# A change to a kernel

A Trainium2 kernel in Tile. Each change is traced through the code before it is run; then its result is given, and at the end why.

## The kernel

This version passes the check below. Parts that the changes do not touch are left out, as marked.

~~~python
from contextlib import ExitStack
import concourse.bass as bass
import concourse.tile as tile
from concourse import mybir
from concourse.masks import make_identity
from concourse._compat import with_exitstack
FP = mybir.dt.float32
BF = mybir.dt.bfloat16
I32 = mybir.dt.int32
AF = mybir.ActivationFunctionType
ALU = mybir.AluOpType
AX = mybir.AxisListType
PSUM = bass.MemoryType.PSUM
P = 128
LN_EPS = 1e-5
ATT_EPS = 1e-7
RMS_EPS = 1e-5
NEG = -1.0e30
LOW = -3.0e38
ET = mybir.EngineType
@with_exitstack
def kernel_body(
    ctx: ExitStack,
    tc: tile.TileContext,
    x: bass.AP,
    W: bass.AP,
    Wi: bass.AP,
    Wf: bass.AP,
    Wg: bass.AP,
    conv_i: bass.AP,
    conv_f: bass.AP,
    g_norm: bass.AP,
    Wo: bass.AP,
    gate_w: bass.AP,
    expert_bias: bass.AP,
    w1: bass.AP,
    w2: bass.AP,
    w3: bass.AP,
    out: bass.AP,
):
    nc = tc.nc
    B, T, C = x.shape
    NB = T // P
    NH = W.shape[0] - 3 * C
    HS = C // NH
    HV = HS + 1
    NG = NH // 4
    NE, _, HID = w1.shape
    CK = conv_i.shape[1]
    FCH = [(f, min(P, HID - f)) for f in range(0, HID, P)]
    f0l = FCH[-1][0]
    HT = B // 2 * NB
    NS = (2 * HT * P + NE * (P - 1)) // P
    assert T == 4 * P and C == P and HS == 8
    const = ctx.enter_context(tc.tile_pool(name="const", bufs=1))
    resid = ctx.enter_context(tc.tile_pool(name="resid", bufs=B))
    lnp = ctx.enter_context(tc.tile_pool(name="ln", bufs=1))
    rp = ctx.enter_context(tc.tile_pool(name="route", bufs=1))
    ps_r = ctx.enter_context(tc.tile_pool(name="ps_r", bufs=3, space=PSUM))
    ps_1 = ctx.enter_context(tc.tile_pool(name="ps_1", bufs=1, space=PSUM))
    wnat = const.tile([P, 4, C], FP, tag="wnat", name="wnat")
    xs = []
    for b in range(B):
        xb = resid.tile([P, NB, C], FP, tag="x", name=f"x0_{b}")
        nc.sync.dma_start(out=xb, in_=x[b].rearrange("(n p) c -> p n c", p=P))
        xs.append(xb)
        if b == 0:
            nc.sync.dma_start(
                out=wnat[:, 0:3, :], in_=W[0 : 3 * C, :].rearrange("(k p) c -> p k c", p=P)
            )
            nc.sync.dma_start(out=wnat[:NH, 3, :], in_=W[3 * C : 3 * C + NH, :])
    gnat = const.tile([NE, C], FP, tag="gnat", name="gnat")
    bias8 = const.tile([P, NE], FP, tag="bias8", name="bias8")
    w13 = const.tile([P, NE, 2, HID], FP, tag="w13", name="w13")
    w2s = const.tile([P, NE, len(FCH), C], FP, tag="w2s", name="w2s")
    hw = const.tile([P, 4, C], FP, tag="hw", name="hw")
    cw = const.tile([P, 2, CK], FP, tag="cw", name="cw")
    gn = const.tile([P, 1], FP, tag="gn", name="gn")
    zero = const.tile([P, C], FP, tag="zero", name="zero")
    xg = [tc.dram_tile([NS * P, C], FP, name=f"xg_{q}") for q in range(2)]
    yg = [tc.dram_tile([NS * P, C], FP, name=f"yg_{q}") for q in range(2)]
    def later_loads():
        nc.sync.dma_start(out=gnat, in_=gate_w)
        nc.sync.dma_start(out=bias8, in_=expert_bias.partition_broadcast(P))
        nc.sync.dma_start(out=cw[:, 0, :], in_=conv_i)
        nc.sync.dma_start(out=cw[:, 1, :], in_=conv_f)
        nc.sync.dma_start(out=gn, in_=g_norm.unsqueeze(1))
        for k, w in enumerate((Wi, Wf, Wg, Wo)):
            nc.sync.dma_start(out=hw[:, k, :], in_=w)
        nc.sync.dma_start(out=w13[:, :, 0, :], in_=w1.rearrange("e c f -> c e f"))
        nc.sync.dma_start(out=w13[:, :, 1, :], in_=w3.rearrange("e c f -> c e f"))
        for k, (f0, fn) in enumerate(FCH):
            nc.sync.dma_start(
                out=w2s[:fn, :, k, :], in_=w2[:, f0 : f0 + fn, :].rearrange("e f c -> f e c")
            )
    def clear(q):
        nc.sync.dma_start(
            out=xg[q].rearrange("(n p) c -> p n c", p=P),
            in_=zero.unsqueeze(1).to_broadcast([P, NS, C]),
        )
    ident = const.tile([P, P], FP, tag="ident", name="ident")
    make_identity(nc, ident)
    ones = const.tile([P, P], FP, tag="ones", name="ones")
    nc.gpsimd.memset(ones, 1.0)
    upto = const.tile([P, P], FP, tag="upto", name="upto")
    nc.gpsimd.affine_select(
        out=upto, in_=ones, pattern=[[1, P]], compare_op=ALU.is_ge, fill=0.0,
        base=0, channel_multiplier=-1,
    )
    after = const.tile([P, P], FP, tag="after", name="after")
    nc.gpsimd.affine_select(
        out=after, in_=ones, pattern=[[-1, P]], compare_op=ALU.is_gt, fill=0.0,
        base=0, channel_multiplier=1,
    )
    negm = const.tile([P, P], FP, tag="negm", name="negm")
    negm4 = const.tile([P, 4, P], BF, tag="negm4", name="negm4")
    identb = const.tile([P, P], BF, tag="identb", name="identb")
    nc.vector.tensor_copy(identb, ident)
    mhalf = const.tile([P, 1], FP, tag="mhalf", name="mhalf")
    nc.vector.memset(mhalf, -0.5)
    aeps = const.tile([P, 1], FP, tag="aeps", name="aeps")
    nc.vector.memset(aeps, ATT_EPS)
    upto_b = const.tile([P, P], BF, tag="upto_b", name="upto_b")
    nc.vector.tensor_tensor(upto_b, upto, ident, ALU.subtract)
    ones_b = const.tile([P, P], BF, tag="ones_b", name="ones_b")
    nc.gpsimd.memset(ones_b, 1.0)
    kidx = const.tile([P, HT], FP, tag="kidx", name="kidx")
    jidx = const.tile([P, NS], FP, tag="jidx", name="jidx")
    nc.gpsimd.iota(
        kidx, pattern=[[P, HT]], base=0, channel_multiplier=0,
        allow_small_or_imprecise_dtypes=True,
    )
    nc.gpsimd.iota(
        jidx, pattern=[[1, NS]], base=0, channel_multiplier=0,
        allow_small_or_imprecise_dtypes=True,
    )
    nc.gpsimd.memset(w2s[HID - f0l :, :, len(FCH) - 1, :], 0.0)
    nc.gpsimd.memset(zero, 0.0)
    eidx = const.tile([P, NE], FP, tag="eidx", name="eidx")
    for e in range(NE):
        nc.gpsimd.memset(eidx[:, e : e + 1], float(e - NE))
    END = object()
    def ring(nm):
        return ps_r.tile([P, 2, T], FP, tag="r", name=nm)
    def run(stream):
        for _ in stream:
            pass
    def chain(*streams):
        for s in streams:
            yield from s
    def both(*streams):
        streams = list(streams)
        while streams:
            streams = [s for s in streams if next(s, END) is not END]
            yield
    def skip(n):
        for _ in range(n):
            yield
    def normed(xb, dst, nm):
        st = lnp.tile([P, NB, nc.vector.BN_STATS_DIM], FP, tag="st", name=f"st_{nm}", bufs=2)
        mv = lnp.tile([P, NB, nc.vector.BN_AGGR_DIM], FP, tag="mv", name=f"mv_{nm}", bufs=2)
        for n in range(NB):
            nc.vector.bn_stats(st[:, n, :], xb[:, n, :])
        for n in range(NB):
            nc.vector.bn_aggr(mv[:, n, :], st[:, n, :])
        rs = lnp.tile([P, NB], FP, tag="rs", name=f"rs_{nm}", bufs=2)
        nc.gpsimd.tensor_scalar(rs, mv[:, :, 1], LN_EPS, None, ALU.add)
        nc.gpsimd.tensor_tensor(rs, rs, mhalf[:, 0:1].to_broadcast([P, NB]), ALU.pow)
        yield
        for n in range(NB):
            nc.vector.tensor_scalar(
                dst[:, n, :], xb[:, n, :], mv[:, n, 0:1], rs[:, n : n + 1],
                ALU.subtract, ALU.mult,
            )
        yield
    def turned(dst, xn, nm):
        ps = ring(f"ps_{nm}")[:, 0, :]
        for n in range(NB):
            nc.tensor.transpose(ps[:, n * P : (n + 1) * P], xn[:, n, :], ident)
        nc.scalar.copy(dst, ps)
    def busy(ps, n):
        for _ in range(n):
            nc.tensor.matmul(
                ps, ident, ident.unsqueeze(1).to_broadcast([P, ps.shape[1] // P, P]),
                start=True, stop=True,
            )
    gT = const.tile([P, NE], FP, tag="gT", name="gT")
    hsel = const.tile([P, NG], FP, tag="hsel", name="hsel")
    wT = const.tile([P, 4, P], FP, tag="wT", name="wT")
    wfk = const.tile([P, CK, C], FP, tag="wfk", name="wfk")
    def weights():
        pw = ring("pw")
        p4 = pw[:, 0, :].rearrange("p (k c) -> p k c", k=4)
        for k in range(3):
            nc.tensor.transpose(p4[:, k, :], wnat[:, k, :], ident)
        nc.tensor.transpose(p4[:, 3, :NH], wnat[:NH, 3, :], ident[:NH, :NH])
        nc.scalar.copy(wT[:, 0:3, :], p4[:, 0:3, :])
        nc.scalar.copy(wT[:, 3, :NH], p4[:, 3, :NH])
        nc.vector.tensor_reduce(
            hsel, ident.rearrange("p (j g d) -> p g j d", g=NG, d=HS), AX.XY, ALU.add
        )
    def later_weights():
        pw = ring("pw2")
        nc.tensor.transpose(pw[:, 0, 0:NE], gnat, ident[:NE, :NE])
        nc.vector.tensor_copy(gT, pw[:, 0, 0:NE])
        dg = rp.tile([P, CK, C], FP, tag="xn", name="dg")
        nc.gpsimd.tensor_tensor(
            dg, ident.unsqueeze(1).to_broadcast([P, CK, C]),
            cw[:, 1, :].unsqueeze(2).to_broadcast([P, CK, C]), ALU.mult,
        )
        yield
        pc = ring("pc")[:, 0, :]
        nc.tensor.matmul(pc, ones, dg, start=True, stop=True)
        nc.vector.tensor_tensor(
            wfk, pc.rearrange("p (k c) -> p k c", k=CK),
            hw[:, 1, :].unsqueeze(1).to_broadcast([P, CK, C]), ALU.mult,
        )
        yield
    def attention(first_half_done):
        ctx_a = ExitStack()
        ap1 = ctx_a.enter_context(tc.tile_pool(name="a1", bufs=1))
        ap2 = ctx_a.enter_context(tc.tile_pool(name="a2", bufs=2))
        od = ps_1.tile([P, T], FP, tag="od", name="od")
        oo = ps_1.tile([P, T], FP, tag="oo", name="oo")
        spare, oo = oo[:, (NB - 1) * P :], oo[:, 0 : (NB - 1) * P]
        gst = []
        for k in range(2):
            gs = ap1.tile([P, 4, T], BF, tag=f"gs{k}", name=f"gs{k}")
            gt = ap1.tile([P, 4, T], BF, tag=f"gt{k}", name=f"gt{k}")
            gst.append((gs, gt))
        def clear_gst(k, eng):
            for t, w in zip(gst[k], (1.0019378662109375, -1.0058441162109375)):
                eng.memset(t.rearrange("p j t -> p (j t)").bitcast(FP), w)
        clear_gst(0, nc.vector)
        pairs = [(i, j) for j in range(NB - 1) for i in range(j + 1, NB)]
        NF = NB - 1
        made = {}
        def gates(b):
            xn = ap1.tile([P, NB, C], FP, tag="xn", name=f"xn_a{b}")
# ... lines 240 to 242 left out
            xnT = ap1.tile([P, T], FP, tag="xnT", name=f"xnT_{b}")
# ... lines 244 to 256 left out
            lq = ap1.tile([P, NB * NH], FP, tag="lq", name=f"lq_{b}")
            rneg = ap1.tile([P, NB * NH], FP, tag="rneg", name=f"rneg_{b}")
# ... lines 259 to 262 left out
            v = ap2.tile([P, NB, NH, HV], FP, tag="v", name=f"v_{b}", bufs=3)
# ... lines 264 to 273 left out
            qT = ap2.tile([P, T], FP, tag="qT", name=f"qT_{b}", bufs=3)
            nc.scalar.copy(qT, pp[:, 0, :])
            yield
            kf = ap2.tile([P, T], FP, tag="kf", name=f"kf_{b}", bufs=3)
# ... lines 278 to 285 left out
            G3 = ap1.tile([P, 3, NB * NH], BF, tag="G3", name=f"G3_{b}")
            rest = ap1.tile([P, NB * NH], FP, tag="rest", name=f"rest_{b}")
# ... lines 288 to 298 left out
            ab = ap2.tile([P, NF * NH + n1 + n2], FP, tag="ab", name=f"ab_{b}", bufs=3)
# ... lines 300 to 304 left out
            GT = ap1.tile([NB * NH, 3, P], BF, tag="GT", name=f"GT_{b}")
# ... lines 306 to 319 left out
            yb = ap2.tile([P, NB, NH, HV], FP, tag="yb", name=f"yb_{b}", bufs=3)
            o = ap2.tile([P, len(pairs), NH, HV], FP, tag="vo", name=f"vo_{b}", bufs=3)
# ... lines 322 to 335 left out
        def absolute(dst, src):
            nc.vector.tensor_scalar(
                dst.bitcast(I32), src.bitcast(I32), 0x7FFFFFFF, None, ALU.bitwise_and
            )
        ROUND = (
# ... lines 341 to 344 left out
        AT = {(t, 0): (0, t * P) for t in range(NB)}
        AT.update({(1, 1): (1, 0), (2, 1): (1, P), (3, 1): (1, 2 * P), (3, 3): (1, 3 * P)})
        AT.update({(2, 2): (2, 0), (3, 2): (2, P)})
        def keys(b, g):
            kT = ap2.tile([P, T], FP, tag="kT", name=f"kT_{b}_{g}")
            nc.gpsimd.tensor_scalar(kT, made[b][1], hsel[:, g : g + 1], None, ALU.mult)
            return kT
# ... lines 352 to 367 left out
        def scores(b, g, qT, kT, rnd):
# ... lines 369 to 379 left out
            for pair in range(2):
                pa = ap2.tile([P, 2, n], FP, tag=f"p{rnd}{pair}", name=f"p_{b}_{g}_{rnd}_{pair}")
# ... lines 382 to 384 left out
        def squared(pas):
            for pa in pas:
                nc.scalar.activation(pa, pa, AF.Square, bias=aeps)
        def faded(pas, rnd, dec):
            for pair, pa in enumerate(pas):
                hs = slice(2 * pair, 2 * pair + 2)
                if rnd == 1:
                    d = pa.rearrange("p u (k c) -> p u k c", c=P)[:, :, 0::3, :]
                    e = dec[:, 1::2, hs, :].rearrange("p k u c -> p u k c")
                else:
                    d, e = pa[:, :, 0:P], dec[:, rnd, hs, :]
                nc.gpsimd.tensor_tensor(d, d, e, ALU.mult)
# ... lines 397 to 413 left out
        def sums(b, g):
            oos = ap2.tile([P, (NB - 1) * P], FP, tag="oos", name=f"oos_{b}_{g}")
            nc.vector.tensor_copy(oos, oo)
            ods = ap2.tile([P, T], FP, tag="ods", name=f"ods_{b}_{g}")
            nc.scalar.copy(ods, od)
            return oos, ods
        def outputs(b, g, ab, yb, oos, ods):
# ... lines 421 to 426 left out
            yo = ap1.tile([P, NB - 1, 4, HV], FP, tag="yo", name=f"yo_{b}_{g}")
# ... lines 428 to 434 left out
        def finish(b, yb):
            rc = ap1.tile([P, NB * NH], FP, tag="rc", name=f"rc_{b}")
# ... lines 437 to 448 left out
        NST = len(steps)
        kts, decs, got = {}, {}, {}
# ... lines 451 to 465 left out
        def point(n, k):
            for b, st in enumerate(ahead):
                if NG * (b - 1) - 3 <= n < NG * max(b, 1) and (b < 2 or k % 2):
                    next(st, None)
            if k % 2 == 0:
                for st in ends:
                    next(st, None)
            if n > 2 * NG + 2 or (n, k) == (2 * NG + 2, 3):
                next(second, None)
        def decays(n):
            decs[n] = ap2.tile([P, NB, 4, P], FP, tag="dec", name=f"dec_{n}")
            for half in range(2):
                decay(*steps[n], half, decs[n])
        for n in range(NST + 2):
            on, prev = n < NST, 0 <= n - 1 < NST
            b, g = steps[min(n, NST - 1)]
            if n + 1 < NST:
                kts[n + 1] = keys(*steps[n + 1])
            tiles = got[n] = {}
            if on:
                tiles[0] = scores(b, g, made[b][0], kts[n], 0)
                squared(tiles[0])
            if prev:
                vb, vg = steps[n - 1]
                v, o = made[vb][2:4]
                values(vg, v, o, got[n - 1], ((0, 0), (1, 0), (2, 0), (1, 1), (2, 1)))
            point(n, 0)
            if on:
# ... lines 494 to 498 left out
            if prev:
                values(vg, v, o, got[n - 1], ((3, 0), (3, 1), (3, 2)))
            point(n, 1)
            if on:
                tiles[2] = scores(b, g, made[b][0], kts[n], 2)
            if prev:
                values(vg, v, o, got[n - 1], ((2, 2), (3, 3)))
                busy(spare, 2)
                copied = sums(vb, vg)
# ... lines 508 to 514 left out
            if n >= 2:
                tb, tg = steps[n - 2]
                outputs(tb, tg, *made[tb][4:6], *last)
                if tg == NG - 1:
                    ends.append(finish(tb, made[tb][5]))
            if prev:
                last = copied
            point(n, 3)
            if n == NG:
                run(later_weights())
                second = first_half_done()
                clear(0)
                clear(1)
        for st in ends:
            run(st)
        run(second)
        ctx_a.close()
    def seqs(q):
        return list(range(q * B // 2, (q + 1) * B // 2))
    dummy = const.tile([P, 1], FP, tag="dummy", name="dummy")
    def route(gen, q, got):
        nm = f"{gen}_{q}"
        xn = rp.tile([P, HT, C], FP, tag="xn", name=f"xn_{nm}")
        bs = seqs(q)
        for k, b in enumerate(bs):
            yield from normed(xs[b], xn[:, k * NB : (k + 1) * NB, :], f"f{nm}_{k}")
        xnT = rp.tile([P, HT, P], FP, tag="xnT", name=f"xnT_{nm}")
        for k in range(len(bs)):
            turned(
                xnT[:, k * NB : (k + 1) * NB, :].rearrange("p n t -> p (n t)"),
                xn[:, k * NB : (k + 1) * NB, :], f"{nm}_{k}",
            )
            yield
        pl = ring(f"pl_{nm}")[:, 0, 0 : HT * NE].rearrange("p (n e) -> p n e", e=NE)
        for n in range(HT):
            nc.tensor.matmul(pl[:, n, :], xnT[:, n, :], gT, start=True, stop=True)
        def small(tag, dt=FP):
            return rp.tile([P, HT, NE], dt, tag=tag, name=f"{tag}_{nm}")
        def col(tag, dt=FP):
            return rp.tile([P, HT], dt, tag=tag, name=f"{tag}_{nm}")
        def wide(c):
            return c.unsqueeze(2).to_broadcast([P, HT, NE])
        def each(c):
            return c.unsqueeze(1).to_broadcast([P, HT, NE])
        sc, key, hot1, hot2, tmp = (small(t) for t in ("sc", "key", "hot1", "hot2", "tmp"))
        hot = small("hot", BF)
        mx = col("mx")
        yield
        nc.vector.tensor_reduce(mx, pl, AX.X, ALU.max)
        nc.vector.tensor_tensor(sc, pl, wide(mx), ALU.subtract)
        nc.scalar.activation(sc, sc, AF.Exp)
        yield
        nc.vector.tensor_reduce(mx, sc, AX.X, ALU.add)
        nc.vector.reciprocal(mx, mx)
        nc.vector.tensor_tensor(sc, sc, wide(mx), ALU.mult)
        nc.vector.tensor_tensor(key, sc, each(bias8), ALU.add)
        best = col("best")
        for k, h in enumerate((hot1, hot2)):
            if k:
                nc.vector.scalar_tensor_tensor(key, hot1, LOW, key, ALU.mult, ALU.add)
            nc.vector.tensor_reduce(best, key, AX.X, ALU.max)
            nc.vector.tensor_tensor(tmp, key, wide(best), ALU.is_equal)
            nc.vector.tensor_tensor(tmp, tmp, each(eidx), ALU.mult)
            nc.vector.tensor_reduce(best, tmp, AX.X, ALU.min)
            nc.vector.tensor_tensor(h, wide(best), each(eidx), ALU.is_equal)
            yield
        nc.vector.tensor_tensor(hot, hot1, hot2, ALU.add)
        yield
        pp = ring(f"pp_{nm}")[:, 0, 0 : (HT + 1) * NE].rearrange("p (n e) -> p n e", e=NE)
        for n in range(HT):
            for m in range(n):
                nc.tensor.matmul(
                    pp[:, n, :], ones_b, hot[:, m, :], start=(m == 0), stop=False
                )
            nc.tensor.matmul(pp[:, n, :], upto_b, hot[:, n, :], start=(n == 0), stop=True)
        for m in range(HT):
            nc.tensor.matmul(
                pp[:, HT, :], ones_b, hot[:, m, :], start=(m == 0), stop=(m == HT - 1)
            )
        xk = []
        for k, h in enumerate((hot1, hot2)):
            nc.vector.tensor_tensor(tmp, sc, h, ALU.mult)
            nc.vector.tensor_reduce(mx, tmp, AX.X, ALU.add)
            t = rp.tile([P, HT, C], FP, tag=f"xk{k}", name=f"xk{k}_{nm}")
            nc.vector.tensor_tensor(t, xn, mx.unsqueeze(2).to_broadcast([P, HT, C]), ALU.mult)
            xk.append(t)
            yield
        cmp_ = rp.tile([P, NE, HT], FP, tag="cmp", name=f"cmp_{nm}")
        nc.vector.tensor_tensor(
            cmp_, pp[:, HT, :].unsqueeze(2).to_broadcast([P, NE, HT]),
            kidx.unsqueeze(1).to_broadcast([P, NE, HT]), ALU.is_gt,
        )
        nb = rp.tile([P, NE], FP, tag="nb", name=f"nb_{nm}")
        nc.vector.tensor_reduce(nb, cmp_, AX.X, ALU.add)
        end = rp.tile([P, NE], FP, tag="end", name=f"end_{nm}")
        nc.vector.tensor_tensor_scan(end, ones[:, 0:NE], nb, 0.0, ALU.mult, ALU.add)
        nc.vector.tensor_tensor(nb, end, nb, ALU.subtract)
        place = small("place")
        nc.vector.scalar_tensor_tensor(
            place, each(nb), float(P), pp[:, 0:HT, :], ALU.mult, ALU.add
        )
        slots = []
        for k, h in enumerate((hot1, hot2)):
            nc.vector.tensor_tensor(tmp, place, h, ALU.mult)
            nc.vector.tensor_reduce(mx, tmp, AX.X, ALU.add)
            t = rp.tile([P, HT], I32, tag=f"slot{k}", name=f"slot{k}_{nm}", bufs=2)
            nc.vector.tensor_copy(t, mx)
            slots.append(t)
        yield
        past = rp.tile([P, NS, NE], FP, tag="past", name=f"past_{nm}")
        nc.vector.tensor_tensor(
            past, jidx.unsqueeze(2).to_broadcast([P, NS, NE]),
            end.unsqueeze(1).to_broadcast([P, NS, NE]), ALU.is_ge,
        )
        ex = rp.tile([P, NS], FP, tag="ex", name=f"ex_{nm}")
        nc.vector.tensor_reduce(ex, past, AX.X, ALU.add)
        offs = rp.tile([P, (NS + 1) // 2 * 2, 2], I32, tag="offs", name=f"offs_{nm}", bufs=2)
        nc.vector.memset(offs, 0)
        for k, step in enumerate((2 * HID, len(FCH) * C)):
            nc.vector.tensor_scalar(
                offs[:, 0:NS, k], ex, float(NE - 1), float(step), ALU.min, ALU.mult
            )
        puts = []
        for n in range(HT):
            for k in range(2):
                put = nc.gpsimd.indirect_dma_start(
                    out=xg[q], out_offset=bass.IndirectOffsetOnAxis(
                        ap=slots[k][:, n : n + 1], axis=0),
                    in_=xk[k][:, n, :], in_offset=None,
                )
                nc.gpsimd.memset(dummy, 0.0)
                tc.declare_no_dep(
                    put.ins, group=f"put_{nm}", reason="no two tokens have the same place"
                )
                tc.add_to_no_dep_group(f"put_{nm}", put.ins)
                puts.append(put.ins)
                yield
        got.extend((slots, offs, puts))
    def expert_pools():
        fp1 = ctx.enter_context(tc.tile_pool(name="f1", bufs=1))
        fp2 = ctx.enter_context(tc.tile_pool(name="f2", bufs=2))
        HP = len(FCH) * P
        NHB = 4
        hs_ = []
        for k in range(NHB):
            h = fp1.tile([P, HP], FP, tag=f"h{k}", name=f"h{k}")
            nc.gpsimd.memset(h[:, HID:], 0.0)
            hs_.append(h)
        GR = 4
        loaded = {}
        def load(gen, q, got, u):
            n = min(GR, NS - u * GR)
            t = fp2.tile([P, GR, C], FP, tag="xb", name=f"xb_{gen}_{q}_{u}", bufs=3)
            ld = nc.sync.dma_start(
                out=t[:, 0:n, :],
                in_=xg[q][u * GR * P : (u * GR + n) * P, :].rearrange("(n p) c -> p n c", p=P),
            )
            for put in got[2]:
                tc.add_manual_dep(
                    ld.ins, put.name,
                    mybir.DependencyInfo(mybir.DependencyClass.Sync, mybir.DependencyReason.DATA),
                    reason="every row is in its place",
                )
            loaded[gen, q, u] = t
        def blocks(gen, q, got, side, ahead=None):
            nm = f"{gen}_{q}"
            slots, offs, puts = got
            w13f = w13.rearrange("p e w f -> p (e w f)")
            w2f = w2s.rearrange("p e k c -> p (e k c)")
            xT, hT, reg, yb = {}, {}, {}, {}
            def turn_x(u):
                n = min(GR, NS - u * GR)
                pt = ring(f"px_{nm}_{u}")[:, 0, :].rearrange("p (n c) -> p n c", c=C)
                for k in range(n):
                    nc.tensor.transpose(pt[:, k, :], loaded[gen, q, u][:, k, :], ident)
                t = fp2.tile([P, GR, P], FP, tag="xT", name=f"xT_{nm}_{u}")
                nc.vector.tensor_copy(t[:, 0:n, :], pt[:, 0:n, :])
                for k in range(n):
                    xT[u * GR + k] = t[:, k, :]
            def first(j):
                if j % 2 == 0:
                    why = "the expert was limited to the last"
                    _, vals = nc.values_load_multi_w_load_instructions(
                        offs[0:1, j : j + 2, :].rearrange("p j k -> p (j k)"),
                        engines=[ET.PE], min_val=0, max_val=(NE - 1) * 2 * HID,
                        skip_runtime_bounds_check_because=why,
                    )
                    for k in range(2):
                        reg[j + k] = tuple(
                            nc.s_assert_within(
                                vals[2 * k + w], 0, (NE - 1) * step,
                                skip_runtime_bounds_check_because=why,
                            )
                            for w, step in enumerate((2 * HID, len(FCH) * C))
                        )
                ph = ring(f"ph_{nm}_{j}")
                for w in range(2):
                    nc.tensor.matmul(
                        ph[:, w, 0:HID], xT[j], w13f[:, bass.ds(reg[j][0] + w * HID, HID)],
                        start=True, stop=True,
                    )
                sl = fp2.tile([P, HID], FP, tag="sl", name=f"sl_{nm}_{j}")
                nc.scalar.activation(sl, ph[:, 0, 0:HID], AF.Silu)
                nc.vector.tensor_tensor(
                    hs_[j % NHB][:, 0:HID], sl, ph[:, 1, 0:HID], ALU.mult
                )
            def turn_h(j):
                pt = ps_1.tile([P, T], FP, tag="od", name=f"pt_{nm}_{j}")[:, 0:HP]
                for k in range(len(FCH)):
                    cols = slice(k * P, (k + 1) * P)
                    nc.tensor.transpose(pt[:, cols], hs_[j % NHB][:, cols], ident)
                hT[j] = fp2.tile([P, HP], FP, tag="hT", name=f"hT_{nm}_{j}")
                nc.scalar.copy(hT[j], pt)
            def second(j):
                py = ps_1.tile([P, T], FP, tag="oo", name=f"py_{nm}_{j}")[:, 0:C]
                for k in range(len(FCH)):
                    nc.tensor.matmul(
                        py, hT[j][:, k * P : (k + 1) * P],
                        w2f[:, bass.ds(reg[j][1] + k * C, C)],
                        start=(k == 0), stop=(k == len(FCH) - 1),
                    )
                u, n = j // GR, j % GR
                if n == 0:
                    yb[u] = fp2.tile([P, GR, C], FP, tag="yb", name=f"yb_{nm}_{u}")
                nc.scalar.copy(yb[u][:, n, :], py)
                if n == GR - 1 or j == NS - 1:
                    nc.sync.dma_start(
                        out=yg[q][u * GR * P : (j + 1) * P, :].rearrange("(n p) c -> p n c", p=P),
                        in_=yb[u][:, 0 : n + 1, :],
                    )
            groups = (NS + GR - 1) // GR
            for u in range(2):
                if (gen, q, u) not in loaded:
                    load(gen, q, got, u)
            turn_x(0)
            for j in range(NS + 3):
                if j % GR == 0 and j // GR + 2 < groups:
                    load(gen, q, got, j // GR + 2)
                if j < NS:
                    first(j)
                if j % GR == 1 and j // GR + 1 < groups:
                    turn_x(j // GR + 1)
                if 2 <= j <= NS + 1:
                    turn_h(j - 2)
                if j >= 3:
                    second(j - 3)
                next(side, None)
                if j == NS - 2 and ahead is not None and ahead[2]:
                    for u in range(2):
                        load(*ahead, u)
        def combine(gen, q, got, i, store):
            nm = f"{gen}_{q}_{i}"
            slots, b = got[0], seqs(q)[i]
            yk = [
                fp1.tile([P, NB, C], FP, tag=f"yk{k}{i}", name=f"yk{k}_{nm}") for k in range(2)
            ]
            for n in range(NB):
                for k in range(2):
                    c = i * NB + n
                    nc.gpsimd.indirect_dma_start(
                        out=yk[k][:, n, :], out_offset=None, in_=yg[q],
                        in_offset=bass.IndirectOffsetOnAxis(ap=slots[k][:, c : c + 1], axis=0),
                    )
                    yield
            yield from skip(0 if store else 1)
            for k in range(2):
                nc.vector.tensor_tensor(xs[b], xs[b], yk[k], ALU.add)
            if store:
                nc.sync.dma_start(out=out[b].rearrange("(n p) c -> p n c", p=P), in_=xs[b])
            yield
        return load, blocks, combine
    def recurrence_pools():
        hp = ctx.enter_context(tc.tile_pool(name="h", bufs=1))
        PAD = CK - 1
        def hgrn(b):
            xn = hp.tile([P, NB, C], FP, tag="xn", name=f"xn_h{b}")
            yield from normed(xs[b], xn, f"h{b}")
            xnT = hp.tile([P, PAD + T], FP, tag="xnT", name=f"xnT_h{b}")
            nc.gpsimd.memset(xnT[:, 0:PAD], 0.0)
            turned(xnT[:, PAD:], xn, f"h{b}")
            yield
            pf = ring(f"pf_{b}")
            for k in range(CK):
                nc.tensor.matmul(
                    pf[:, 0, :], wfk[:, k, :], xnT[:, k : k + T],
                    start=(k == 0), stop=(k == CK - 1),
                )
            nc.tensor.matmul(pf[:, 1, :], hw[:, 0, :], xnT[:, PAD:], start=True, stop=True)
            def full(tag):
                return hp.tile([P, T], FP, tag=tag, name=f"{tag}_{b}", bufs=2)
            raw = hp.tile([P, PAD + T], FP, tag="raw", name=f"raw_{b}", bufs=2)
            nc.gpsimd.memset(raw[:, 0:PAD], 0.0)
            nc.scalar.copy(raw[:, PAD:], pf[:, 1, :])
            fg, si, sg, om, o, o2, acc = (
                full(t) for t in ("fg", "si", "sg", "om", "o", "o2", "acc")
            )
            nc.scalar.activation(fg, pf[:, 0, :], AF.Tanh, scale=0.5)
            yield
            nc.gpsimd.tensor_scalar(om, fg, -0.5, 0.5, ALU.mult, ALU.add)
            nc.gpsimd.tensor_scalar(fg, fg, 0.5, 0.5, ALU.mult, ALU.add)
            nc.vector.tensor_scalar(acc, raw[:, 0:T], cw[:, 0, 0:1], None, ALU.mult)
            nc.vector.scalar_tensor_tensor(
                acc, raw[:, 1 : 1 + T], cw[:, 0, 1:2], acc, ALU.mult, ALU.add
            )
            pg = ring(f"pg_{b}")[:, 0, :]
            nc.tensor.matmul(pg, hw[:, 2, :], xnT[:, PAD:], start=True, stop=True)
            yield
            for k in range(2, CK):
                nc.vector.scalar_tensor_tensor(
                    acc, raw[:, k : k + T], cw[:, 0, k : k + 1], acc, ALU.mult, ALU.add
                )
            nc.scalar.activation(sg, pg, AF.Silu)
            yield
            nc.scalar.activation(si, acc, AF.Silu)
            nc.gpsimd.tensor_tensor(si, si, om, ALU.mult)
            yield
            yield
            nc.vector.tensor_tensor_scan(o, fg, si, 0.0, ALU.mult, ALU.add)
            nc.scalar.activation(o2, o, AF.Square)
            yield
            nc.vector.scalar_tensor_tensor(sg, o, gn, sg, ALU.mult, ALU.mult)
            yield
            pss = ring(f"pss_{b}")
            for n in range(NB):
                cols = slice(n * P, (n + 1) * P)
                nc.tensor.matmul(
                    pss[:, 0, n : n + 1], o2[:, cols], ones[:, 0:1], start=True, stop=True
                )
            for n in range(NB):
                cols = slice(n * P, (n + 1) * P)
                nc.tensor.matmul(pss[:, 1, cols], sg[:, cols], hw[:, 3, :], start=True, stop=True)
            ym = hp.tile([P, NB, C], FP, tag="ym", name=f"ym_{b}", bufs=2)
            nc.scalar.copy(ym, pss[:, 1, :].rearrange("p (n c) -> p n c", c=C))
            rr = hp.tile([P, NB], FP, tag="rr", name=f"rr_{b}", bufs=2)
            nc.vector.tensor_scalar(rr, pss[:, 0, 0:NB], 1.0 / C, RMS_EPS, ALU.mult, ALU.add)
            nc.gpsimd.tensor_tensor(rr, rr, mhalf[:, 0:1].to_broadcast([P, NB]), ALU.pow)
            yield
            yield
            for n in range(NB):
                nc.vector.scalar_tensor_tensor(
                    xs[b][:, n, :], ym[:, n, :], rr[:, n : n + 1], xs[b][:, n, :],
                    ALU.mult, ALU.add,
                )
            yield
        return hgrn
    with tc.manual_schedule():
        nc.scalar.preload_act_table_set("natural_log_exp_and_others")
        gots = {(gen, q): [] for gen in (1, 2) for q in range(2)}
        busy(ring("busy_0")[:, 0, :], 3)
        weights()
        attention(lambda: route(1, 0, gots[1, 0]))
        load, blocks, combine = expert_pools()
        hgrn = recurrence_pools()
        def go(gen, q, side, ahead=None):
            blocks(gen, q, gots[gen, q], side, ahead and (*ahead, gots[ahead]))
        def then(gen, q, go_on):
            got = gots[gen, q]
            b0, b1 = seqs(q)
            if go_on:
                yield from both(
                    chain(combine(gen, q, got, 0, False), hgrn(b0)),
                    chain(skip(2 * NB), combine(gen, q, got, 1, False), hgrn(b1)),
                )
                yield from route(gen + 1, q, gots[gen + 1, q])
            else:
                yield from combine(gen, q, got, 0, True)
                yield from combine(gen, q, got, 1, True)
        s = route(1, 1, gots[1, 1])
        go(1, 0, s, (1, 1))
# ... lines 884 to 889 left out
        run(s)
        s = then(2, 0, False)
        go(2, 1, s)
        run(s)
        run(then(2, 1, False))
_INS = [
    "L0_attn_a_x", "L0_attn_a_W", "L0_attn_b_Wi", "L0_attn_b_Wf", "L0_attn_b_Wg",
# ... lines 897 to 899 left out
_OUTS = [((4, 512, 128), "float32")]
def kernel(**inputs):
    import numpy as _np
    import concourse.bacc as _bacc
    import concourse.tile as _tile
    from concourse import mybir as _mybir
    from concourse.bass_utils import run_bass_kernel_spmd as _run
    nc = _bacc.Bacc("TRN2", target_bir_lowering=False, num_devices=1)
    arrays, args = {}, []
    for name in _INS:
        a = _np.ascontiguousarray(inputs[name])
        arrays[f"in_{name}_dram"] = a
        args.append(nc.dram_tensor(f"in_{name}_dram", a.shape, _mybir.dt.from_np(a.dtype), kind="ExternalInput").ap())
    for i, (shape, dtype) in enumerate(_OUTS):
        dt = _mybir.dt.from_np(_np.dtype(dtype))
        args.append(nc.dram_tensor(f"out_{i}_dram", shape, dt, kind="ExternalOutput").ap())
    with _tile.TileContext(nc) as tc:
        kernel_body(tc, *args)
    r = _run(nc, [arrays], core_ids=[0])
    got = tuple(r.results[0][f"out_{i}_dram"] for i in range(len(_OUTS)))
    return got[0]
~~~

## The check

Each version is built for the chip and then run in the instruction-level simulator with its race detector on. The run must end, and the outputs must be finite and agree with the reference within bounds. A version can fail by a data race, a semaphore race, a deadlock, NaN or inf, wrong values, a read of memory that it has not written, or a refusal by the build. The simulator fills memory that was never written with NaN and refuses most reads of bytes that still belong to an earlier tile. Tile gives a tile its slot at its first write; tiles of one tag take their slots in the order in which the code first writes them, while other ready work may be reordered; a deadlock over slots is found when the kernel is built.

## Change 1, to the kernel above

~~~diff
--- before.py
+++ after.py
@@ -51,6 +51,8 @@
     f0l = FCH[-1][0]
     HT = B // 2 * NB
     NS = (2 * HT * P + NE * (P - 1)) // P
+    NR = 2 * HT * P
+    CW = C + 1
     assert T == 4 * P and C == P and HS == 8
     const = ctx.enter_context(tc.tile_pool(name="const", bufs=1))
     resid = ctx.enter_context(tc.tile_pool(name="resid", bufs=B))
@@ -77,8 +79,11 @@
     cw = const.tile([P, 2, CK], FP, tag="cw", name="cw")
     gn = const.tile([P, 1], FP, tag="gn", name="gn")
     zero = const.tile([P, C], FP, tag="zero", name="zero")
-    xg = [tc.dram_tile([NS * P, C], FP, name=f"xg_{q}") for q in range(2)]
-    yg = [tc.dram_tile([NS * P, C], FP, name=f"yg_{q}") for q in range(2)]
+    spare_rows = const.tile([P, NS], I32, tag="spare_rows", name="spare_rows")
+    halves = [(gen, q) for gen in (1, 2) for q in range(2)]
+    xg = {h: tc.dram_tile([NS * P, CW], FP, name=f"xg_{h[0]}_{h[1]}") for h in halves}
+    yg = {h: tc.dram_tile([NR + NS * P, C], FP, name=f"yg_{h[0]}_{h[1]}") for h in halves}
+    xk = [const.tile([P, HT, CW], FP, tag=f"xk{k}", name=f"xk{k}") for k in range(2)]
     def later_loads():
         nc.sync.dma_start(out=gnat, in_=gate_w)
         nc.sync.dma_start(out=bias8, in_=expert_bias.partition_broadcast(P))
@@ -93,11 +98,12 @@
             nc.sync.dma_start(
                 out=w2s[:fn, :, k, :], in_=w2[:, f0 : f0 + fn, :].rearrange("e f c -> f e c")
             )
-    def clear(q):
+    def clear(h):
+        places = xg[h].rearrange("(n p) c -> p n c", p=P)
         nc.sync.dma_start(
-            out=xg[q].rearrange("(n p) c -> p n c", p=P),
-            in_=zero.unsqueeze(1).to_broadcast([P, NS, C]),
+            out=places[:, :, 0:C], in_=zero.unsqueeze(1).to_broadcast([P, NS, C])
         )
+        nc.sync.dma_start(out=places[:, :, C:CW].bitcast(I32), in_=spare_rows.unsqueeze(2))
     ident = const.tile([P, P], FP, tag="ident", name="ident")
     make_identity(nc, ident)
     ones = const.tile([P, P], FP, tag="ones", name="ones")
@@ -135,7 +141,18 @@
         allow_small_or_imprecise_dtypes=True,
     )
     nc.gpsimd.memset(w2s[HID - f0l :, :, len(FCH) - 1, :], 0.0)
+    rows = const.tile([P, 2 * HT], I32, tag="rows", name="rows")
+    nc.gpsimd.iota(
+        rows.rearrange("p (i n) -> p i n", n=NB), pattern=[[T, 4], [1, NB]],
+        base=0, channel_multiplier=NB,
+    )
+    nc.gpsimd.iota(spare_rows, pattern=[[P, NS]], base=NR, channel_multiplier=1)
     nc.gpsimd.memset(zero, 0.0)
+    dummy = const.tile([P, 1], FP, tag="dummy", name="dummy")
+    for k in range(2):
+        nc.gpsimd.tensor_copy(
+            xk[k][:, :, C].bitcast(I32), rows[:, k * HT : (k + 1) * HT]
+        )
     eidx = const.tile([P, NE], FP, tag="eidx", name="eidx")
     for e in range(NE):
         nc.gpsimd.memset(eidx[:, e : e + 1], float(e - NE))
@@ -523,15 +540,14 @@
             if n == NG:
                 run(later_weights())
                 second = first_half_done()
-                clear(0)
-                clear(1)
+                for h in halves:
+                    clear(h)
         for st in ends:
             run(st)
         run(second)
         ctx_a.close()
     def seqs(q):
         return list(range(q * B // 2, (q + 1) * B // 2))
-    dummy = const.tile([P, 1], FP, tag="dummy", name="dummy")
     def route(gen, q, got):
         nm = f"{gen}_{q}"
         xn = rp.tile([P, HT, C], FP, tag="xn", name=f"xn_{nm}")
@@ -591,13 +607,12 @@
             nc.tensor.matmul(
                 pp[:, HT, :], ones_b, hot[:, m, :], start=(m == 0), stop=(m == HT - 1)
             )
-        xk = []
         for k, h in enumerate((hot1, hot2)):
             nc.vector.tensor_tensor(tmp, sc, h, ALU.mult)
             nc.vector.tensor_reduce(mx, tmp, AX.X, ALU.add)
-            t = rp.tile([P, HT, C], FP, tag=f"xk{k}", name=f"xk{k}_{nm}")
-            nc.vector.tensor_tensor(t, xn, mx.unsqueeze(2).to_broadcast([P, HT, C]), ALU.mult)
-            xk.append(t)
+            nc.vector.tensor_tensor(
+                xk[k][:, :, 0:C], xn, mx.unsqueeze(2).to_broadcast([P, HT, C]), ALU.mult
+            )
             yield
         cmp_ = rp.tile([P, NE, HT], FP, tag="cmp", name=f"cmp_{nm}")
         nc.vector.tensor_tensor(
@@ -638,18 +653,25 @@
         for n in range(HT):
             for k in range(2):
                 put = nc.gpsimd.indirect_dma_start(
-                    out=xg[q], out_offset=bass.IndirectOffsetOnAxis(
+                    out=xg[gen, q], out_offset=bass.IndirectOffsetOnAxis(
                         ap=slots[k][:, n : n + 1], axis=0),
                     in_=xk[k][:, n, :], in_offset=None,
                 )
-                nc.gpsimd.memset(dummy, 0.0)
-                tc.declare_no_dep(
-                    put.ins, group=f"put_{nm}", reason="no two tokens have the same place"
-                )
-                tc.add_to_no_dep_group(f"put_{nm}", put.ins)
+                alone(put, f"put_{nm}", "no two tokens have the same place")
                 puts.append(put.ins)
-                yield
-        got.extend((slots, offs, puts))
+                yield "dma"
+        got.extend((offs, puts, []))
+    def alone(put, group, why):
+        nc.gpsimd.memset(dummy, 0.0)
+        tc.declare_no_dep(put.ins, group=group, reason=why)
+        tc.add_to_no_dep_group(group, put.ins)
+    def behind(ld, puts, why):
+        for put in puts:
+            tc.add_manual_dep(
+                ld.ins, put.name,
+                mybir.DependencyInfo(mybir.DependencyClass.Sync, mybir.DependencyReason.DATA),
+                reason=why,
+            )
     def expert_pools():
         fp1 = ctx.enter_context(tc.tile_pool(name="f1", bufs=1))
         fp2 = ctx.enter_context(tc.tile_pool(name="f2", bufs=2))
@@ -664,21 +686,16 @@
         loaded = {}
         def load(gen, q, got, u):
             n = min(GR, NS - u * GR)
-            t = fp2.tile([P, GR, C], FP, tag="xb", name=f"xb_{gen}_{q}_{u}", bufs=3)
+            t = fp2.tile([P, GR, CW], FP, tag="xb", name=f"xb_{gen}_{q}_{u}", bufs=4)
             ld = nc.sync.dma_start(
                 out=t[:, 0:n, :],
-                in_=xg[q][u * GR * P : (u * GR + n) * P, :].rearrange("(n p) c -> p n c", p=P),
-            )
-            for put in got[2]:
-                tc.add_manual_dep(
-                    ld.ins, put.name,
-                    mybir.DependencyInfo(mybir.DependencyClass.Sync, mybir.DependencyReason.DATA),
-                    reason="every row is in its place",
-                )
+                in_=xg[gen, q][u * GR * P : (u * GR + n) * P, :].rearrange("(n p) c -> p n c", p=P),
+            )
+            behind(ld, got[1], "every row is in its place")
             loaded[gen, q, u] = t
         def blocks(gen, q, got, side, ahead=None):
             nm = f"{gen}_{q}"
-            slots, offs, puts = got
+            offs, _, sent = got
             w13f = w13.rearrange("p e w f -> p (e w f)")
             w2f = w2s.rearrange("p e k c -> p (e k c)")
             xT, hT, reg, yb = {}, {}, {}, {}
@@ -686,7 +703,7 @@
                 n = min(GR, NS - u * GR)
                 pt = ring(f"px_{nm}_{u}")[:, 0, :].rearrange("p (n c) -> p n c", c=C)
                 for k in range(n):
-                    nc.tensor.transpose(pt[:, k, :], loaded[gen, q, u][:, k, :], ident)
+                    nc.tensor.transpose(pt[:, k, :], loaded[gen, q, u][:, k, 0:C], ident)
                 t = fp2.tile([P, GR, P], FP, tag="xT", name=f"xT_{nm}_{u}")
                 nc.vector.tensor_copy(t[:, 0:n, :], pt[:, 0:n, :])
                 for k in range(n):
@@ -737,17 +754,21 @@
                 if n == 0:
                     yb[u] = fp2.tile([P, GR, C], FP, tag="yb", name=f"yb_{nm}_{u}")
                 nc.scalar.copy(yb[u][:, n, :], py)
-                if n == GR - 1 or j == NS - 1:
-                    nc.sync.dma_start(
-                        out=yg[q][u * GR * P : (j + 1) * P, :].rearrange("(n p) c -> p n c", p=P),
-                        in_=yb[u][:, 0 : n + 1, :],
-                    )
+            def send(j):
+                u, n = j // GR, j % GR
+                put = nc.gpsimd.indirect_dma_start(
+                    out=yg[gen, q], out_offset=bass.IndirectOffsetOnAxis(
+                        ap=loaded[gen, q, u][:, n, C:CW].bitcast(I32), axis=0),
+                    in_=yb[u][:, n, :], in_offset=None,
+                )
+                alone(put, f"send_{nm}", "no two results have the same row, but unread ones")
+                sent.append(put.ins)
             groups = (NS + GR - 1) // GR
             for u in range(2):
                 if (gen, q, u) not in loaded:
                     load(gen, q, got, u)
             turn_x(0)
-            for j in range(NS + 3):
+            for j in range(NS + 4):
                 if j % GR == 0 and j // GR + 2 < groups:
                     load(gen, q, got, j // GR + 2)
                 if j < NS:
@@ -756,27 +777,29 @@
                     turn_x(j // GR + 1)
                 if 2 <= j <= NS + 1:
                     turn_h(j - 2)
-                if j >= 3:
+                if 3 <= j <= NS + 2:
                     second(j - 3)
-                next(side, None)
+                if j >= 4:
+                    send(j - 4)
+                if next(side, None) != "dma":
+                    next(side, None)
                 if j == NS - 2 and ahead is not None and ahead[2]:
                     for u in range(2):
                         load(*ahead, u)
         def combine(gen, q, got, i, store):
-            nm = f"{gen}_{q}_{i}"
-            slots, b = got[0], seqs(q)[i]
-            yk = [
-                fp1.tile([P, NB, C], FP, tag=f"yk{k}{i}", name=f"yk{k}_{nm}") for k in range(2)
-            ]
-            for n in range(NB):
-                for k in range(2):
-                    c = i * NB + n
-                    nc.gpsimd.indirect_dma_start(
-                        out=yk[k][:, n, :], out_offset=None, in_=yg[q],
-                        in_offset=bass.IndirectOffsetOnAxis(ap=slots[k][:, c : c + 1], axis=0),
-                    )
-                    yield
-            yield from skip(0 if store else 1)
+            nm, b = f"{gen}_{q}_{i}", seqs(q)[i]
+            yk = []
+            for k in range(2):
+                t = fp1.tile([P, NB, C], FP, tag=f"yk{k}{i}", name=f"yk{k}_{nm}")
+                r = (2 * k + i) * T
+                ld = nc.sync.dma_start(
+                    out=t, in_=yg[gen, q][r : r + T, :].rearrange("(p n) c -> p n c", n=NB)
+                )
+                behind(ld, got[2], "every result is in its row")
+                yk.append(t)
+            yield
+            if not store:
+                yield from skip(2)
             for k in range(2):
                 nc.vector.tensor_tensor(xs[b], xs[b], yk[k], ALU.add)
             if store:
@@ -787,9 +810,9 @@
         hp = ctx.enter_context(tc.tile_pool(name="h", bufs=1))
         PAD = CK - 1
         def hgrn(b):
-            xn = hp.tile([P, NB, C], FP, tag="xn", name=f"xn_h{b}")
+            xn = hp.tile([P, NB, C], FP, tag="xn", name=f"xn_h{b}", bufs=2)
             yield from normed(xs[b], xn, f"h{b}")
-            xnT = hp.tile([P, PAD + T], FP, tag="xnT", name=f"xnT_h{b}")
+            xnT = hp.tile([P, PAD + T], FP, tag="xnT", name=f"xnT_h{b}", bufs=2)
             nc.gpsimd.memset(xnT[:, 0:PAD], 0.0)
             turned(xnT[:, PAD:], xn, f"h{b}")
             yield
@@ -873,7 +896,7 @@
             if go_on:
                 yield from both(
                     chain(combine(gen, q, got, 0, False), hgrn(b0)),
-                    chain(skip(2 * NB), combine(gen, q, got, 1, False), hgrn(b1)),
+                    chain(combine(gen, q, got, 1, False), hgrn(b1)),
                 )
                 yield from route(gen + 1, q, gots[gen + 1, q])
             else:
~~~

### Trace

1. The diff, hunk by hunk.
 - Constants: NR = 2·HT·P and CW = C+1 = 129.
 - DRAM: `xg` and `yg` become dicts keyed (gen, q). `xg` rows grow to 129 words and `yg` gains NR rows in front.
 - Const tiles: `spare_rows` [P, NS] I32, `rows` [P, 2·HT] I32, `xk0`/`xk1` [P, HT, 129] moved out of `rp`, `dummy` created earlier.
 - `clear(h)`: two DMAs, columns 0:C and column C.
 - `route`: writes `xk[k][:, :, 0:C]`, puts into `xg[gen, q]`, yields "dma", returns (offs, puts, []).
 - Helpers: `alone`, `behind`.
 - `load`: tile [P, 4, 129], tag "xb" with 4 slots.
 - `blocks`: plain stores of `yb` become indirect `send(j)`; the loop has NS+4 trips; the side may take two steps per trip.
 - `combine`: gathers become plain loads of `yg`.
 - `hgrn`: `xn` and `xnT` get 2 slots; the two streams lose their stagger.

2. Row numbers. B = 4, T = 512, NB = 4, HT = 8, so NR = 2048 and `rows` has 16 columns. The iota `pattern=[[T, 4], [1, NB]]`, multiplier NB, gives 512·i + n + 4p, 4×4 = 16 columns. Slice k holds i = 2k and 2k+1. `combine` reads from `r = (2 * k + i) * T` as `(p n) c`, row r + 4p + n. Partition p, block n of sequence i, choice k agree on both sides. First: k=0, i=0, n=0, p=0 is row 0; last: 1536 + 508 + 3 = 2047. The layout matches `xs[b][:, n, :]`.

3. Spare rows. `spare_rows[p, n]` = 2048 + 128n + p, and `clear` places it at xg row n·128 + p. The largest is NR + NS·P − 1, the last row of `yg`. Can two sends hit one row? Each real (token, choice) has its own row, and each empty place its own spare row. Repeated indices, which the Trainium skill warns about in a scatter, therefore do not occur.

4. Who writes the index word before `send` reads it? `xk[k][:, :, C].bitcast(I32)` is written by `nc.gpsimd.tensor_copy` from `rows`, values below 2^24, so an fp32 path keeps them exact. The put carries `xk[k][:, n, :]`, all 129 words, FP to FP, without a cast. Empty places get the word from the second DMA of `clear`. `load` fetches 129 columns and `send` reads `[:, n, C:CW].bitcast(I32)`, [P, 1]. The last group loads only 0:n and `send` uses only those n. Transposes take `0:C`, so the integer bits never reach arithmetic. The operands of that `nc.gpsimd.tensor_copy` are SBUF only, on an engine that has SBUF access.

5. Order of clears and puts. All four clears are written at n == NG, before any `next(second)` can issue a put, since `first_half_done()` only makes a generator. Puts name all of `xg[gen, q]`, so they overlap both clears. The group removes ordering among its own puts only; the first put waits and the later ones issue behind it from the same queue. Loads wait on every put through `behind(ld, got[1], ...)`.

6. Reuse of `xk` without new tiles: could route(1,1) overwrite values that the puts of route(1,0) still read? Previously slot release ordered this; now it is an ordinary write after read on one tile, covering columns 0:C that the puts read. Tile tracks that dependency, and the group exempts puts only against one another. Column C is never rewritten.

7. Is all of `yg` that `combine` reads written? Each of the 2048 routed pairs sits in some place below NS·P, and `send` runs for j = 0..NS−1 (trips 4..NS+3). Rows 0..2047 are each written once. `behind(ld, got[2], ...)` waits on all members of `sent`, the same list object stored in `got`. `combine` is a generator and looks at `got[2]` on its first step. In the printed calls, `then(2, 0, False)` is made before `go(2, 1, s)` and run inside it; `then(2, 1, False)` runs after `go(2, 1, s)`. Lines 884 to 889, which drive the middle calls, are left out.

8. Slots of "xb". Tile u is now held until send(4u+3) in trip 4u+7. At trip 4u, `load` of u+2 happens with u−1, u, u+1 live; u−2 had its last send in trip 4u−1. That is four, matching `bufs=4`. At trip NS−2 the two ahead loads come after send(NS−6); blocks NS−5..NS−1 remain, five in a row, which span at most two groups. Two plus two is four. With three slots this would be tight; four closes it.

9. Slots of "yb", two. Group u is sent by trip 4u+7; group u+2 is first written by second(4u+8) in trip 4u+11. `second` writes block j in trip j+3 and `send` reads it in trip j+4, so the ACT copy precedes in program order and Tile supplies the wait. The bounds `3 <= j <= NS + 2` keep `second` within 0..NS−1.

10. Lockstep streams: can PSUM ring "r", three slots, be exhausted? In `hgrn`, `pf`, `pss` and the `turned` tile are read before the step's yield. `pg` is written in one step and read in the next, so both streams hold two. `first` uses one ring tile and issues its readers in the same call; `turn_x` likewise. Peak unread is three including the new one. Could `px` wait on `pg_b0`, read later on ACT behind a copy that needs the PE? The free-pool allocation lets it take the slot of `ph`, whose readers are already issued. `route` holds only `pl` or `pp`, and only after `both` ends. No cycle is forced.

11. Lockstep SBUF. `st`, `mv`, `rs`, `raw`, `ym`, `rr` and the `full` tags have two slots; `xn` and `xnT` now have two as well; `yk{k}{i}` is separate for each i. Each stream touches its own `xs[b]`.

12. Ahead and side stepping. If route(1,1) has not ended by trip NS−2, `ahead[2]` is empty and the loads wait for the next `blocks`, after `run(s)`. `both` yields None, so it gets two steps; exhausted generators return None harmlessly.

13. Space. Moving `xk` adds 64 bytes, plus two small index tiles. The expert stage grows about 2.1 KiB for "xb" and 4 KiB for `xn`/`xnT`, where the attention pools are already closed. NE and HID are not printed, so no total can be formed.

14. Forecast. The riskiest new access is `combine`'s plain read of rows scattered by `send`; `behind(ld, got[2], "every result is in its row")` with the unique rows of steps 2 and 3 closes it. The next is the ring under lockstep, which stays at three. No failing place was found, so a pass is expected; the remaining risk is in the allocator and the omitted lines.

Verdict before the run: it passes the check (chance of passing: 80 in 100).

### Result

The version passed the check. It also gave the right result on a Trainium2 chip.

## Why change 1 passed

A near version deadlocked:

~~~text
DeadlockException: Deadlock detected!
Tile xb_1_1_4_4142 (needed by I-4143, InstDMACopy from kernel.py::689) is waiting for a slot of tag 'xb' of pool 'f2' (bufs=4); all of that tag's slots are held by xb_1_1_0_3796, xb_1_1_1_3798, xb_1_1_2_3807, xb_1_1_3_3974.
Tile xnT_h1_3932 (needed by I-3933, InstMemset from kernel.py::815) is waiting for a slot of tag 'xnT' of pool 'h' (bufs=1); all of that tag's slots are held by xnT_h0_3924.
If the tiles on a line above must be live at the same time, raise bufs= for their tag or give some of them another tag.
  line 938, in kernel: with _tile.TileContext(nc) as tc:
~~~

From that version to this one (the hunks that bear on the fault; 4 others are left out):

~~~diff
--- before.py
+++ after.py
@@ -810,7 +811,7 @@
         PAD = CK - 1
         def hgrn(b):
-            xn = hp.tile([P, NB, C], FP, tag="xn", name=f"xn_h{b}")
+            xn = hp.tile([P, NB, C], FP, tag="xn", name=f"xn_h{b}", bufs=2)
             yield from normed(xs[b], xn, f"h{b}")
-            xnT = hp.tile([P, PAD + T], FP, tag="xnT", name=f"xnT_h{b}")
+            xnT = hp.tile([P, PAD + T], FP, tag="xnT", name=f"xnT_h{b}", bufs=2)
             nc.gpsimd.memset(xnT[:, 0:PAD], 0.0)
             turned(xnT[:, PAD:], xn, f"h{b}")
~~~

The place most likely to break is `hgrn` once the change removes `skip(2 * NB)`, a lag of 8 side steps. `both` then runs `hgrn(b0)` and `hgrn(b1)` step by step together. Stream 0 clears the head of `xnT` in its third step, reads it for `pf` in the fourth and for `pg` in the fifth, while stream 1 writes its own `xnT` in the same third step. Two tiles are therefore live, and `name=f"xnT_h{b}", bufs=2` provides for them. The previous kernel, with one slot, was protected by the lag.

The near version has the default slot (`bufs=1`). Its message says that `xnT_h1_3932`, needed by memset I-3933, waits while `xnT_h0_3924` holds the only slot. The rest of the cycle is likely this: the memset and the ACT copy into `xnT_h1` stall; `pf` of stream 1 reads that tile and is written before `pg` of stream 0 under the same ring tag, so `pg`, the last reader of `xnT_h0`, cannot run. The message names no ring tile as waiting for a slot. `send` also stands behind the memset on Pool, so the four `xb` slots stay full and `xb_1_1_4_4142` waits. The second slot for `xn` rests on the same lockstep, but the message does not name `xn`; that slot alone was not run.

The deciding rule comes from the code and the message: tiles live together need as many slots.

The trace in hindsight. Step 11 decided it: "`xn` and `xnT` now have two as well" is the line that holds, though it was not followed to what one slot would do, and step 14 ranks other accesses as riskiest.

Step 10 is false in "only after `both` ends": `route(1, 0)` runs inside `attention` and `route(1, 1)` is the side of `go(1, 0, s, (1, 1))`, both before any printed `both`; inside `then` it does follow `both`. Its claim that `px` can take the slot of `ph` is a guess about the allocator; the pass settles that no slot cycle arises in this build.

Steps 7 and 12 rest partly on the left-out calls after `go(1, 0, s, (1, 1))`. The slot counts in steps 8 and 9 and the row numbers in steps 2 and 3 recount correctly.

To carry over. When a change removes the lag between two generator streams that share pool tags, count for each tag the step of its first write and of its last read in both streams, and check that its `bufs` covers the tiles live at once.
